# Combine phase reworked to handle two token tiles per step, with deeper rings, split gather semaphores and later stores

A Trainium2 kernel in raw Bass, reviewed for correctness before it was run.

## The reference

~~~python
import numpy as np
import jax
import jax.numpy as jnp
def _softmax(x, axis=-1):
    return jax.nn.softmax(x, axis=axis)
def _gelu(x):
    return jax.nn.gelu(x, approximate=True)
def _silu(x):
    return jax.nn.silu(x)
def _sigmoid(x):
    return jax.nn.sigmoid(x)
def _layernorm(x, axis=-1, eps=1e-05):
    m = jnp.mean(x, axis=axis, keepdims=True)
    v = jnp.var(x, axis=axis, keepdims=True)
    return (x - m) / jnp.sqrt(v + eps)
def _scatter_add(tgt, idx, src, axis=0):
    return tgt.at[idx].add(src)
def _segment_sum(src, seg, n):
    return jax.ops.segment_sum(src, seg, n)
kernel_name = 'mk_sandwich_d1_jaxref_r4_c83c6a'
def setup_inputs(seed: int=0):
    np.random.seed(seed)
    _w = jnp.asarray
    def _L0_attn_setup():
        import jax, jax.numpy as jnp
        import numpy as np
        import math
        D_MODEL = 256
        D_STATE = 16
        D_INNER = 512
        DT_RANK = 64
        DT_MIN, DT_MAX = (0.001, 0.1)
        BATCH, SEQ_LEN = (4, 1024)
        key = jax.random.key(seed)
        k_x, k_wx, k_wdt, k_dt = jax.random.split(key, 4)
        x = jax.random.normal(k_x, (BATCH, SEQ_LEN, D_INNER), dtype=jnp.float32)
        A_log = jnp.log(jnp.tile(jnp.arange(1, D_STATE + 1, dtype=jnp.float32), (D_INNER, 1)))
        D_skip = jnp.ones((D_INNER,), dtype=jnp.float32)
        W_x = jax.random.normal(k_wx, (D_INNER, DT_RANK + 2 * D_STATE), dtype=jnp.float32) / math.sqrt(D_INNER)
        W_dt = jax.random.normal(k_wdt, (DT_RANK, D_INNER), dtype=jnp.float32) / math.sqrt(DT_RANK)
        dt_init = jnp.exp(jax.random.uniform(k_dt, (D_INNER,), dtype=jnp.float32) * (math.log(DT_MAX) - math.log(DT_MIN)) + math.log(DT_MIN))
        b_dt = dt_init + jnp.log(-jnp.expm1(-dt_init))
        return {'x': x, 'A_log': A_log, 'D_skip': D_skip, 'W_x': W_x, 'W_dt': W_dt, 'b_dt': b_dt}
    _L0_attn_in = _L0_attn_setup()
    def _L0_ffn_setup():
        import jax, jax.numpy as jnp
        import numpy as np
        from jax import lax
        DIM = 512
        E = 8
        K = 2
        RANK = 32
        CAP_FACTOR = 1.25
        def gelu(x):
            return jax.nn.gelu(x, approximate=False)
        def _moe_forward(x, gate_w, w1, b1, w2, b2, wd, wu, sw1, sb1, sw2, sb2, swd, swu):
            B, S, D = x.shape
            T = B * S
            cap = max(1, int(T * CAP_FACTOR / E))
            xt = x.reshape(T, D)
            logits = xt @ gate_w
            probs_full = jax.nn.softmax(logits, axis=-1)
            top_p, top_i = lax.top_k(probs_full, K)
            out = jnp.zeros_like(xt)
            for k in range(K):
                e = top_i[:, k]
                w = top_p[:, k]
                onehot = jax.nn.one_hot(e, E, dtype=jnp.int32)
                pos_all = jnp.cumsum(onehot, axis=0) - 1
                pos = jnp.take_along_axis(pos_all, e[:, None], axis=1)[:, 0]
                keep = pos < cap
                pos_c = jnp.where(keep, pos, cap)
                buf = jnp.zeros((E, cap, D), x.dtype).at[e, pos_c].set(xt * keep[:, None].astype(x.dtype), mode='drop')
                h = gelu(jnp.einsum('ecd,edf->ecf', buf, w1) + b1[:, None, :])
                y = jnp.einsum('ecf,efd->ecd', h, w2) + b2[:, None, :]
                a = jnp.einsum('ecr,erd->ecd', gelu(jnp.einsum('ecd,edr->ecr', buf, wd)), wu)
                y = y + a
                tok = y[e, jnp.minimum(pos_c, cap - 1)]
                out = out + tok * keep[:, None].astype(x.dtype) * w[:, None]
            sh = gelu(xt @ sw1 + sb1) @ sw2 + sb2
            sh = sh + gelu(xt @ swd) @ swu
            out = out + 0.2 * sh
            return out.reshape(B, S, D)
        key = jax.random.key(seed)
        ks = jax.random.split(key, 16)
        s = 0.02
        d, h = (DIM, 4 * DIM)
        inp = {'x': jax.random.normal(ks[0], (4, 512, d), dtype=jnp.float32), 'gate_w': jax.random.normal(ks[1], (d, E), dtype=jnp.float32) * s, 'w1': jax.random.normal(ks[2], (E, d, h), dtype=jnp.float32) * s, 'b1': jnp.zeros((E, h), dtype=jnp.float32), 'w2': jax.random.normal(ks[3], (E, h, d), dtype=jnp.float32) * s, 'b2': jnp.zeros((E, d), dtype=jnp.float32), 'wd': jax.random.normal(ks[4], (E, d, RANK), dtype=jnp.float32) * s, 'wu': jax.random.normal(ks[5], (E, RANK, d), dtype=jnp.float32) * s, 'sw1': jax.random.normal(ks[6], (d, h), dtype=jnp.float32) * s, 'sb1': jnp.zeros((h,), dtype=jnp.float32), 'sw2': jax.random.normal(ks[7], (h, d), dtype=jnp.float32) * s, 'sb2': jnp.zeros((d,), dtype=jnp.float32), 'swd': jax.random.normal(ks[8], (d, RANK), dtype=jnp.float32) * s, 'swu': jax.random.normal(ks[9], (RANK, d), dtype=jnp.float32) * s}
        return inp
    _L0_ffn_in = _L0_ffn_setup()
    _d = {'L0_attn_x': _L0_attn_in['x'], 'L0_attn_A_log': _L0_attn_in['A_log'], 'L0_attn_D_skip': _L0_attn_in['D_skip'], 'L0_attn_W_x': _L0_attn_in['W_x'], 'L0_attn_W_dt': _L0_attn_in['W_dt'], 'L0_attn_b_dt': _L0_attn_in['b_dt'], 'L0_ffn_gate_w': _L0_ffn_in['gate_w'], 'L0_ffn_w1': _L0_ffn_in['w1'], 'L0_ffn_b1': _L0_ffn_in['b1'], 'L0_ffn_w2': _L0_ffn_in['w2'], 'L0_ffn_b2': _L0_ffn_in['b2'], 'L0_ffn_wd': _L0_ffn_in['wd'], 'L0_ffn_wu': _L0_ffn_in['wu'], 'L0_ffn_sw1': _L0_ffn_in['sw1'], 'L0_ffn_sb1': _L0_ffn_in['sb1'], 'L0_ffn_sw2': _L0_ffn_in['sw2'], 'L0_ffn_sb2': _L0_ffn_in['sb2'], 'L0_ffn_swd': _L0_ffn_in['swd'], 'L0_ffn_swu': _L0_ffn_in['swu']}
    _x0 = _d['L0_attn_x']
    _d['L0_attn_x'] = jax.random.normal(jax.random.fold_in(jax.random.key(seed), 1), (1, 4096, 512), dtype=_x0.dtype)
    del _x0
    return _d
def reference(L0_attn_x, L0_attn_A_log, L0_attn_D_skip, L0_attn_W_x, L0_attn_W_dt, L0_attn_b_dt, L0_ffn_gate_w, L0_ffn_w1, L0_ffn_b1, L0_ffn_w2, L0_ffn_b2, L0_ffn_wd, L0_ffn_wu, L0_ffn_sw1, L0_ffn_sb1, L0_ffn_sw2, L0_ffn_sb2, L0_ffn_swd, L0_ffn_swu):
    def _L0_attn_ref(x, A_log, D_skip, W_x, W_dt, b_dt):
        import jax, jax.numpy as jnp
        import numpy as np
        import math
        D_MODEL = 256
        D_STATE = 16
        D_INNER = 512
        DT_RANK = 64
        DT_MIN, DT_MAX = (0.001, 0.1)
        BATCH, SEQ_LEN = (4, 1024)
        N = D_STATE
        xp = jnp.einsum('bld,de->ble', x, W_x)
        dt_low = xp[..., :DT_RANK]
        B_proj = xp[..., DT_RANK:DT_RANK + N]
        C_proj = xp[..., DT_RANK + N:]
        dt = jax.nn.softplus(jnp.einsum('blr,rd->bld', dt_low, W_dt) + b_dt)
        A = -jnp.exp(A_log)
        def step(h, inp):
            dt_t, Bp_t, C_t, x_t = inp
            dA = jnp.exp(dt_t[..., None] * A)
            h = dA * h + (dt_t * x_t)[..., None] * Bp_t[:, None, :]
            y = jnp.einsum('bdn,bn->bd', h, C_t)
            return (h, y)
        h0 = jnp.zeros((x.shape[0], D_INNER, N), dtype=x.dtype)
        xs = (jnp.swapaxes(dt, 0, 1), jnp.swapaxes(B_proj, 0, 1), jnp.swapaxes(C_proj, 0, 1), jnp.swapaxes(x, 0, 1))
        _, ys = jax.lax.scan(step, h0, xs)
        y = jnp.swapaxes(ys, 0, 1) + x * D_skip
        return y
    def _L0_ffn_ref(x, gate_w, w1, b1, w2, b2, wd, wu, sw1, sb1, sw2, sb2, swd, swu):
        import jax, jax.numpy as jnp
        import numpy as np
        from jax import lax
        DIM = 512
        E = 8
        K = 2
        RANK = 32
        CAP_FACTOR = 1.25
        def gelu(x):
            return jax.nn.gelu(x, approximate=False)
        def _moe_forward(x, gate_w, w1, b1, w2, b2, wd, wu, sw1, sb1, sw2, sb2, swd, swu):
            B, S, D = x.shape
            T = B * S
            cap = max(1, int(T * CAP_FACTOR / E))
            xt = x.reshape(T, D)
            logits = xt @ gate_w
            probs_full = jax.nn.softmax(logits, axis=-1)
            top_p, top_i = lax.top_k(probs_full, K)
            out = jnp.zeros_like(xt)
            for k in range(K):
                e = top_i[:, k]
                w = top_p[:, k]
                onehot = jax.nn.one_hot(e, E, dtype=jnp.int32)
                pos_all = jnp.cumsum(onehot, axis=0) - 1
                pos = jnp.take_along_axis(pos_all, e[:, None], axis=1)[:, 0]
                keep = pos < cap
                pos_c = jnp.where(keep, pos, cap)
                buf = jnp.zeros((E, cap, D), x.dtype).at[e, pos_c].set(xt * keep[:, None].astype(x.dtype), mode='drop')
                h = gelu(jnp.einsum('ecd,edf->ecf', buf, w1) + b1[:, None, :])
                y = jnp.einsum('ecf,efd->ecd', h, w2) + b2[:, None, :]
                a = jnp.einsum('ecr,erd->ecd', gelu(jnp.einsum('ecd,edr->ecr', buf, wd)), wu)
                y = y + a
                tok = y[e, jnp.minimum(pos_c, cap - 1)]
                out = out + tok * keep[:, None].astype(x.dtype) * w[:, None]
            sh = gelu(xt @ sw1 + sb1) @ sw2 + sb2
            sh = sh + gelu(xt @ swd) @ swu
            out = out + 0.2 * sh
            return out.reshape(B, S, D)
        return _moe_forward(x, gate_w, w1, b1, w2, b2, wd, wu, sw1, sb1, sw2, sb2, swd, swu)
    x = L0_attn_x
    x = x + _layernorm(_L0_attn_ref(_layernorm(x, axis=-1), L0_attn_A_log, L0_attn_D_skip, L0_attn_W_x, L0_attn_W_dt, L0_attn_b_dt), axis=-1)
    x = x + _layernorm(_L0_ffn_ref(_layernorm(x, axis=-1), L0_ffn_gate_w, L0_ffn_w1, L0_ffn_b1, L0_ffn_w2, L0_ffn_b2, L0_ffn_wd, L0_ffn_wu, L0_ffn_sw1, L0_ffn_sb1, L0_ffn_sw2, L0_ffn_sb2, L0_ffn_swd, L0_ffn_swu), axis=-1)
    return x
_drawn_inputs = setup_inputs
def setup_inputs(seed=0):
    import zlib
    import numpy as np
    out = dict(_drawn_inputs(seed))
    spreads = {'L0_attn_D_skip': (1.0, 0.2),
     'L0_ffn_b1': (0.0, 0.1),
     'L0_ffn_b2': (0.0, 0.1),
     'L0_ffn_sb1': (0.0, 0.1),
     'L0_ffn_sb2': (0.0, 0.1)}
    factors = {}
    for name, (base, spread) in spreads.items():
        noise = np.random.default_rng([zlib.crc32(name.encode()), seed]).standard_normal(out[name].shape)
        drawn = base * np.exp(spread * noise) if base else spread * noise
        out[name] = jnp.asarray(drawn.astype(out[name].dtype))
    for name, factor in factors.items():
        out[name] = (out[name] * factor).astype(out[name].dtype)
    return out
~~~

## The kernel before

This version passed the check below.

Parts that the change does not touch are left out, as marked.

~~~python
from contextlib import ExitStack
import concourse.bass as bass
from concourse import mybir
F32 = mybir.dt.float32
F32R = mybir.dt.float32r
I32 = mybir.dt.int32
ALU = mybir.AluOpType
ACT = mybir.ActivationFunctionType
AXX = mybir.AxisListType.X
P = 128
T, D = 4096, 512
NS, RANK = 16, 64
DT = D // P
CH = 512
CT = CH // P
NCH = T // CH
NT = T // P
E, K = 8, 2
CAP = int(T * 1.25 / E)
SLOTS = K * CAP
FF, LR = 4 * D, 32
FC = FF // P
EPS = 1e-5
# ... lines 24 to 52 left out
def prepare(nc, sem, const, x, A_log, D_skip, W_x, W_dt, b_dt, dt_d, dtx_d, bc_d, skip_d):
    ident, A_neg, eps = const["ident"], const["A_neg"], const["eps"]
    NX = RANK + 2 * NS
    with ExitStack() as ctx:
        def sb(name, shape, dt=F32):
            return ctx.enter_context(nc.sbuf_tensor(name, shape, dt))
        def two(name, shape):
            return [sb(f"{name}{q}", shape) for q in range(2)]
        wx = sb("wx", [P, DT, NX])
# ... lines 62 to 75 left out
        psT = [ctx.enter_context(nc.psum_tensor(f"a_psT{q}", [P, CH], F32)) for q in range(2)]
        psX = ctx.enter_context(nc.psum_tensor("a_psX", [P, CH], F32))
        psZ = ctx.enter_context(nc.psum_tensor("a_psZ", [P, DT, CH], F32))
# ... lines 79 to 89 left out
        STORES = 5 * 16
        block = ctx.enter_context(nc.Block("prepare"))
        @block.sync
        def _(sp):
            def load(i, q):
                c = i * 2 + q
                pass_gate(sp, s_xn, (c - 1) * CT, g_sp)
                sp.dma_start(xin[q][:, :, :], x[bass.ds(c * CH, CH), :].rearrange("(t p) d -> p t d", p=P))\
                    .then_inc(s_xin[q], 16)
            def store(i, q):
                c = i * 2 + q
                cols = bass.ds(c * CH, CH)
# ... lines 102 to 116 left out
        def _(pool):
            nc.gpsimd.memset(ident[:, :], 0.0).then_inc(s_ident0, 1)
            nc.gpsimd.memset(eps[:, :], EPS).then_inc(s_eps, 1)
            pool.wait_ge(s_ident0, 1)
            nc.gpsimd.affine_select(out=ident[:, :], in_=ident[:, :], compare_op=ALU.not_equal, fill=1.0,
                                    base=0, pattern=[[-1, P]], channel_multiplier=1).then_inc(s_ident, 1)
            pool.wait_ge(s_w, 64)
            def skip(i, q):
# ... lines 125 to 127 left out
                for t in range(CT):
                    nc.gpsimd.tensor_tensor(sk[q][:, t, :], xn[q][:, t, :], dbc[:, :], ALU.mult).then_inc(s_sk, 1)
            def rest(i, q):
                c = i * 2 + q
                pool.wait_ge(s_d, c + 1)
                nc.gpsimd.tensor_tensor(au[q][:, :, :], au[q][:, :, :], w1[q][:, :, :], ALU.subtract).then_inc(s_n, 1)
                pool.wait_ge(s_a, c + 1)
                pool.wait_ge(s_n, c + 1)
                nc.gpsimd.tensor_tensor(lg[q][:, :, :], rz[q][:, :, :], au[q][:, :, :], ALU.add).then_inc(s_dt, 1)
            staged(pool, (1, skip), (2, rest))
        @block.scalar
        def _(act):
# ... lines 140 to 148 left out
            act.wait_ge(s_w, 64)
            def norm(i, q):
                c = i * 2 + q
                act.wait_ge(s_mv, (c + 1) * CT)
                nc.scalar.activation(sd[q][:, :], mv[q][:, :, 1], ACT.Sqrt, bias=eps[:, :]).then_inc(s_sd, 1)
                act.wait_ge(s_nm, c + 1)
                after(act, s_sk, (c - 1) * CT)
                after(act, s_xT, (c - 1) * DT)
                for t in range(CT):
                    nc.scalar.activation(xn[q][:, t, :], xin[q][:, t, :], ACT.Identity, bias=nmr[q][:, t:t + 1],
                                         scale=rstd[q][:, t:t + 1]).then_inc(s_xn, 1)
            def project(i, q):
                c = i * 2 + q
# ... lines 162 to 165 left out
            def decay(i, q):
# ... lines 167 to 170 left out
                act.wait_ge(s_az, c + 1)
                nc.scalar.activation(au[q][:, :, :], au[q][:, :, :], ACT.Exp, scale=-1.0).then_inc(s_u, 1)
            def log(i, q):
                c = i * 2 + q
# ... lines 175 to 180 left out
        def _(dve):
            dve.wait_ge(s_ea, 1)
            nc.vector.tensor_scalar(A_neg[:, :, :], A_neg[:, :, :], -1.0, None, ALU.mult).then_inc(s_A, 1)
            dve.wait_ge(s_w, 64)
            def stats(i, q):
                c = i * 2 + q
                dve.wait_ge(s_xin[q], (i + 1) * 16)
                for t in range(CT):
                    nc.vector.bn_stats(st[q][:, t, :], xin[q][:, t, :]).then_inc(s_st, 1)
                after(dve, s_sd, c - 1)
                for t in range(CT):
                    pass_gate(dve, s_st, c * CT + t + 1, g_dve)
                    nc.vector.bn_aggr(mv[q][:, t, :], st[q][:, t, :]).then_inc(s_mv, 1)
            def scale(i, q):
                c = i * 2 + q
                dve.wait_ge(s_sd, c + 1)
                after(dve, s_xn, (c - 1) * CT)
                nc.vector.reciprocal(rstd[q][:, :], sd[q][:, :]).then_inc(s_rs, 1)
                dve.wait_ge(s_rs, c + 1)
                dve.wait_ge(s_mv, (c + 1) * CT)
                nc.vector.scalar_tensor_tensor(nmr[q][:, :], mv[q][:, :, 0], -1.0, rstd[q][:, :], ALU.mult, ALU.mult)\
                    .then_inc(s_nm, 1)
            def evacuate(i, q):
                c = i * 2 + q
# ... lines 205 to 216 left out
            def one_plus(i, q):
                c = i * 2 + q
                dve.wait_ge(s_u, c + 1)
                after(dve, s_n, c - 1)
                nc.vector.tensor_scalar(w1[q][:, :, :], au[q][:, :, :], 1.0, None, ALU.add).then_inc(s_w1, 1)
            def logs(i, q):
                c = i * 2 + q
                dve.wait_ge(s_lg, c + 1)
                nc.vector.tensor_scalar(w1[q][:, :, :], w1[q][:, :, :], -1.0, None, ALU.add).then_inc(s_d, 1)
                nc.vector.scalar_tensor_tensor(rz[q][:, :, :], rz[q][:, :, :], 0.0, lg[q][:, :, :], ALU.max, ALU.add)\
                    .then_inc(s_a, 1)
            def product(i, q):
                c = i * 2 + q
                dve.wait_ge(s_dt, c + 1)
                nc.vector.tensor_tensor(dx[q][:, :, :], lg[q][:, :, :], xnT[q][:, :, :], ALU.mult).then_inc(s_dx, 1)
            staged(dve, (2, take_z), (0, stats), (3, product), (1, evacuate), (0, scale), (2, one_plus), (2, logs))
        @block.tensor
# ... lines 234 to 258 left out
def scan(nc, sem, const, x, dt_d, dtx_d, bc_d, skip_d, x1_d):
    ident, A_neg, eps, mv1 = const["ident"], const["A_neg"], const["eps"], const["mv_x1"]
    NU = NS * DT
    NU_, NH_, NP_ = 3, 6, 6
    with ExitStack() as ctx:
        def sb(name, shape, dt=F32):
            return ctx.enter_context(nc.sbuf_tensor(name, shape, dt))
        def two(name, shape):
            return [sb(f"{name}{q}", shape) for q in range(2)]
        dts, dtx = two("dts", [P, DT, CH]), two("dtxs", [P, DT, CH])
# ... lines 269 to 281 left out
        psA = [ctx.enter_context(nc.psum_tensor(f"b_psA{q}", [P, CH], F32)) for q in range(2)]
        psB = [ctx.enter_context(nc.psum_tensor(f"b_psB{q}", [P, CH], F32)) for q in range(2)]
        psY = [ctx.enter_context(nc.psum_tensor(f"b_psY{t}", [P, D], F32)) for t in range(CT)]
# ... lines 285 to 295 left out
        def _(sp):
            def load(i, q):
# ... lines 298 to 308 left out
                sp.dma_start(skp[q][:, :, :], skip_d[rows, :].rearrange("(t p) d -> p t d", p=P))\
                    .then_inc(s_pl[q], 16)
                sp.dma_start(xr[q][:, :, :], x[rows, :].rearrange("(t p) d -> p t d", p=P)).then_inc(s_pl[q], 16)
            def store(i, q):
                c = i * 2 + q
                pass_gate(sp, s_x1, (c + 1) * CT, g_sp)
# ... lines 315 to 322 left out
        def _(act):
            def decay(c, q, k):
                n, d = k // DT, k % DT
                after(act, s_h, c * NU + k - 1)
                nc.scalar.activation(psA[k % 2][:, :], dts[q][:, d, :], ACT.Exp,
                                     scale=A_neg[:, d, n:n + 1]).then_inc(s_dA, 1)
            def keep(c, k):
                act.wait_ge(s_h, c * NU + k + 1)
                nc.scalar.copy(carry[:, k:k + 1], h[(k % NH_)][:, CH - 1:CH]).then_inc(s_ca, 1)
            def std(c):
                act.wait_ge(s_mv, (c + 1) * CT)
                nc.scalar.activation(sd[:, :], mv[:, :, 1], ACT.Sqrt, bias=eps[:, :]).then_inc(s_sd, 1)
            def norm(c, q):
                act.wait_ge(s_nm, c + 1)
                for t in range(CT):
                    nc.scalar.activation(yo[q][:, t, :], ys[:, t, :], ACT.Identity, bias=nmr[:, t:t + 1],
                                         scale=rstd[:, t:t + 1]).then_inc(s_yn, 1)
            act.wait_ge(s_c0, 1)
            def body(i, q):
# ... lines 342 to 358 left out
        def _(dve):
            nc.vector.memset(carry[:, :], 0.0).then_inc(s_c0, 1)
            def drive(c, q, k):
                n, d = k // DT, k % DT
                dve.wait_ge(s_bb, c * NS + n + 1)
                after(dve, s_h, c * NU + k - NU_ + 1)
                nc.vector.tensor_tensor(u[k % NU_][:, :], dtx[q][:, d, :], psB[n % 2][:, :], ALU.mult).then_inc(s_u, 1)
            def recur(c, k):
                g = c * NU + k
# ... lines 368 to 375 left out
                nc.vector.tensor_tensor_scan(h[k % NH_][:, :], psA[k % 2][:, :], u[k % NU_][:, :],
                                             carry[:, k:k + 1], ALU.mult, ALU.add).then_inc(s_h, 1)
            def take(c, q):
                dve.wait_ge(s_pl[q], (c - q) * 16 + 32)
                dve.wait_ge(s_y, (c + 1) * NU)
                after(dve, s_yn, c * CT)
                for t in range(CT):
                    nc.vector.tensor_tensor(ys[:, t, :], psY[t][:, :], skp[q][:, t, :], ALU.add).then_inc(s_ys, 1)
            def stats(c):
                dve.wait_ge(s_ys, (c + 1) * CT)
                for t in range(CT):
                    nc.vector.bn_stats(st[:, t, :], ys[:, t, :]).then_inc(s_st, 1)
            def aggregate(c):
                after(dve, s_sd, c)
                pass_gate(dve, s_st, (c + 1) * CT, g_dve)
                for t in range(CT):
                    nc.vector.bn_aggr(mv[:, t, :], st[:, t, :]).then_inc(s_mv, 1)
            def scale(c):
                dve.wait_ge(s_sd, c + 1)
                after(dve, s_yn, c * CT)
                nc.vector.reciprocal(rstd[:, :], sd[:, :]).then_inc(s_rs, 1)
                dve.wait_ge(s_rs, c + 1)
                nc.vector.scalar_tensor_tensor(nmr[:, :], mv[:, :, 0], -1.0, rstd[:, :], ALU.mult, ALU.mult)\
                    .then_inc(s_nm, 1)
            def residual(c, q):
                dve.wait_ge(s_yn, (c + 1) * CT)
                for t in range(CT):
                    nc.vector.tensor_tensor(yo[q][:, t, :], yo[q][:, t, :], xr[q][:, t, :], ALU.add).then_inc(s_x1, 1)
            def stats_x1(c, q):
                dve.wait_ge(s_x1, (c + 1) * CT)
                for t in range(CT):
                    nc.vector.bn_stats(st2[:, t, :], yo[q][:, t, :]).then_inc(s_st2, 1)
            def aggregate_x1(c):
                pass_gate(dve, s_st2, (c + 1) * CT, g_dve)
                for t in range(CT):
                    nc.vector.bn_aggr(mv2[:, t, :], st2[:, t, :]).then_inc(s_mv2, 1)
                dve.wait_ge(s_mv2, (c + 1) * CT)
                nc.vector.tensor_copy(mv1[:, bass.ds(c * CT, CT), :], mv2[:, :, :]).then_inc(s_mv1, 1)
            def body(i, q):
                c = i * 2 + q
# ... lines 416 to 445 left out
        def _(pool):
            nc.gpsimd.memset(sel[:, :, :], 0.0).then_inc(s_sel0, 1)
            pool.wait_ge(s_sel0, 1)
            nc.gpsimd.affine_select(out=sel[:, :, :], in_=sel[:, :, :], compare_op=ALU.not_equal, fill=1.0,
# ... lines 450 to 490 left out
J = FC + 1
BT = 4
SB = T // (BT * P)
ST = SLOTS // P
EB = ((0, 2), (2, 4), (6, 4))
PIECES = 4 + 2 * FC
RING = 4
FRONT = (2, 6, 10, 14)
PICKED = 4 + 6 * K
LEAD = 3
def experts(nc, sem, const, w, x1_d, xt_d, sh_d, y_d, idx_d):
    ident, eps, mv1 = const["ident"], const["eps"], const["mv_x1"]
    wgt, row_g = const["wgt"], const["row_g"]
    with ExitStack() as ctx:
        def sb(name, shape, dt=F32, where=ctx):
            return where.enter_context(nc.sbuf_tensor(name, shape, dt))
# ... lines 507 to 510 left out
        X = [(sb(f"X{n}h", [P, DT, r], F32R), sb(f"X{n}l", [P, DT, r], F32R)) for n, r in (("a", 512), ("b", 512))]
# ... lines 512 to 525 left out
        OH = sb("OH", [P, K, NT, E], F32, rt)
        RA = sb("RA", [P, K, NT, E], F32, rt)
        RB = sb("RB", [P, K, NT, E], F32, rt)
# ... lines 529 to 535 left out
        psH = [ctx.enter_context(nc.psum_tensor(f"c_psH{q}", [P, 512], F32)) for q in range(2)]
        psT = [ctx.enter_context(nc.psum_tensor(f"c_psT{q}", [P, DT, P], F32)) for q in range(2)]
        psY = [ctx.enter_context(nc.psum_tensor(f"c_psY{t}", [P, D], F32)) for t in range(BT)]
# ... lines 539 to 563 left out
        X_OF = (2, 0, 1)
# ... lines 565 to 586 left out
        SHARED_W = (w["sw1"], w["sw2"], w["swd"], w["swu"])
        y_v = y_d.rearrange("(e p j) d -> e p j d", e=E, j=ST)
        @block.sync
        def _(sp):
# ... lines 591 to 598 left out
            def row_in(b, t):
                at, q = shared(b), t % 2
                pass_gate(sp, s_T, at["t0"] + t - 1, g_sp)
                pass_gate(sp, s_xts[q], (at["th"] + t // 2) * 16, g_sp)
                sp.dma_start(xrow[q][:, :], x1_d[bass.ds(b * (BT * P) + t * P, P), :]).then_inc(s_xrow[q], 16)
            def row_out(b, t):
                q = t % 2
                pass_gate(sp, s_norm, b * BT + t + 1, g_sp)
                sp.dma_start(xt_d[bass.ds(b * (BT * P) + t * P, P), :], xrow[q][:, :]).then_inc(s_xts[q], 16)
            def rows(b):
                for t in range(BT):
                    row_in(b, t)
                    row_out(b, t)
            def store(at, dest):
                for t in range(at["n"]):
                    pass_gate(sp, s_yev, at["t0"] + t + 1, g_sp)
# ... lines 615 to 658 left out
        def _(act):
            def convert(s, w_, used=None):
                _, view, hi, _ = piece(SHARED_W, w_)
                act.wait_ge(s_raw[w_ % RING], (s * (PIECES // RING) + w_ // RING + 1) * 16)
                if used is not None:
                    act.wait_ge(s_mm2, used)
                nc.scalar.copy(hi, view).then_inc(s_whi, 1)
            def convert_chunk(s, j, old=None):
                for w_ in pieces_of(j):
                    convert(s, w_, None if old is None else old["B"] * J + j + 1)
            def normalise(b, t):
# ... lines 670 to 672 left out
                nc.scalar.activation(xrow[t % 2][:, :], xrow[t % 2][:, :], ACT.Identity,
                                     bias=nm1[:, bass.ds(col, 1)], scale=rs1[:, bass.ds(col, 1)]).then_inc(s_norm, 1)
            def x_hi(at, xb, used, t):
                act.wait_ge(s_T, at["t0"] + t + 1)
                if used is not None:
                    after(act, s_mm1, used)
                nc.scalar.copy(X[xb][0][:, :, t * P:(t + 1) * P], psT[t % 2][:, :, :]).then_inc(s_xhi, 1)
            def run(at, b1, logits=False, nxt=None, wset=None, lead=False):
                G, n = at["B"] * J, at["n"]
                for j in range(J):
# ... lines 683 to 692 left out
                    else:
                        if logits and j == 1:
                            act.wait_ge(s_lP, at["B"] + 1)
                        nc.scalar.activation(h32[:, 0:n * P], psH[j % 2][:, 0:n * P], ACT.Gelu,
                                             bias=b1[:, j - 1:j]).then_inc(s_gelu, 1)
                    if nxt and j - 1 in FRONT and FRONT.index(j - 1) < nxt[0]["n"]:
                        x_hi(*nxt[:3], FRONT.index(j - 1))
                    if wset is not None and j >= LEAD:
                        convert_chunk(wset, j - LEAD, at)
                if wset is not None:
                    for j in range(J - LEAD, J):
                        convert_chunk(wset, j, at)
            nc.scalar.activation(rs1[:, :], mv1[:, :, 1], ACT.Sqrt, bias=eps[:, :]).then_inc(s_sd, 1)
            act.wait_ge(s_pad, 2)
            act.wait_ge(s_gin, 16)
            nc.scalar.copy(L1h[:, :, LR:LR + E], graw[:, :, :]).then_inc(s_ghi, 1)
            act.wait_ge(s_nm, 1)
            for t in range(BT):
                normalise(0, t)
# ... lines 712 to 731 left out
            def expert_blocks(e, last=False):
                def nxt(e_, k):
                    return (expert(e_, k), X_OF[k], (expert(e_, k)["B"] - 2) * J, None)
                pass_gate(act, s_gelu, expert(e, 0)["B"] * J, g_act)
                nc.scalar.copy(b1e[:, :], b1T[:, bass.ds(e * FC, FC)]).then_inc(s_b1e, 1)
                act.wait_ge(s_b1e, e + 1)
                run(expert(e, 0), b1e, nxt=nxt(e, 1))
# ... lines 739 to 747 left out
        def _(pool):
            def lows(s, j):
                for w_ in pieces_of(j):
                    _, view, hi, lo = piece(SHARED_W, w_)
                    pool.wait_ge(s_whi, s * PIECES + w_ + 1)
                    nc.gpsimd.tensor_tensor(lo, view, hi.bitcast(F32), ALU.subtract).then_inc(s_wlo, 1)
            def gather(e, k, t):
                at = expert(e, k)
                pass_gate(pool, s_T, at["t0"] + t - 1, g_pool)
                nc.gpsimd.indirect_dma_start(
                    out=xrow[t % 2][:, :], out_offset=None, in_=xt_d[:, :],
                    in_offset=bass.IndirectOffsetOnAxis(ap=idx[:, EB[k][0] + t:EB[k][0] + t + 1], axis=0),
                    bounds_check=T - 1).then_inc(s_xg[t % 2], 16)
            def slots(e):
                pass_gate(pool, s_T, expert(e, 0)["t0"], g_pool)
                pool.dma_start(idx[:, :], idx_d[bass.ds(e * SLOTS, SLOTS), :].rearrange("(p j) o -> p (j o)", j=ST))\
                    .then_inc(s_idx, 16)
                pass_gate(pool, s_idx, (e + 1) * 16, g_pool)
            nc.gpsimd.memzero(L1h[:, :, :]).then_inc(s_pad, 1)
            nc.gpsimd.memzero(L1l[:, :, :]).then_inc(s_pad, 1)
            nc.gpsimd.memset(U[:, :], 1.0).then_inc(s_rc, 1)
            nc.gpsimd.memset(ones[:, :], 1.0).then_inc(s_rc, 1)
            nc.gpsimd.iota(tok[:, :], [[P, NT]], base=0, channel_multiplier=1).then_inc(s_rc, 1)
            nc.gpsimd.memset(zero_i, 0).then_inc(s_rc, 1)
            for e in range(E):
                nc.gpsimd.memset(w8[:, e:e + 1], float(E - e)).then_inc(s_rc, 1)
            pool.wait_ge(s_rc, 4 + E)
            nc.gpsimd.affine_select(out=U[:, :], in_=U[:, :], compare_op=ALU.is_gt, fill=0.0,
# ... lines 776 to 786 left out
            for k in range(K):
                for t in range(NT):
                    nc.gpsimd.indirect_dma_start(
                        out=idx_d[:, :], out_offset=bass.IndirectOffsetOnAxis(ap=row_s[:, k, t:t + 1], axis=0),
                        in_=tok[:, t:t + 1], in_offset=None,
                        bounds_check=E * SLOTS - 1, oob_is_err=False).then_inc(s_sc, 16)
            pool.wait_ge(s_sc, K * NT * 16)
            for q in range(2):
# ... lines 795 to 813 left out
        def _(dve):
            def x_lo(at, xb, t):
                dve.wait_ge(s_xhi, at["t0"] + t + 1)
                cols = slice(t * P, (t + 1) * P)
                nc.vector.tensor_tensor(X[xb][1][:, :, cols], psT[t % 2][:, :, :], X[xb][0][:, :, cols].bitcast(F32),
                                        ALU.subtract).then_inc(s_xlo, 1)
            def run(at, bias_count, logits=False, nxt=None, extra=None):
                G, n = at["B"] * J, at["n"]
                for j in range(J):
# ... lines 823 to 840 left out
                for t in range(n):
                    after(dve, s_yst[t % 2], (at["th"] + t // 2) * 16)
                    nc.vector.tensor_tensor(yst[t % 2][:, :], psY[t][:, :], b2bc[:, :], ALU.add).then_inc(s_yev, 1)
            count = [0]
            def step(ins):
# ... lines 846 to 857 left out
            def router2():
# ... lines 859 to 864 left out
                for k in range(K):
                    step(v.tensor_reduce(wgt[:, k, :], lg[:, :, :], AXX, ALU.max))
                    step(v.tensor_tensor(RB[:, k, :, :], lg[:, :, :], over_e(wgt[:, k, :]), ALU.is_equal))
                    step(v.tensor_tensor(RB[:, k, :, :], RB[:, k, :, :], w8b, ALU.mult))
                    step(v.tensor_reduce(mx[:, k, :], RB[:, k, :, :], AXX, ALU.max))
                    step(v.tensor_tensor(OH[:, k, :, :], RB[:, k, :, :], over_e(mx[:, k, :]), ALU.is_equal))
                    if k + 1 < K:
                        step(v.scalar_tensor_tensor(lg[:, :, :], OH[:, k, :, :], -2.0, lg[:, :, :],
                                                    ALU.mult, ALU.add))
                assert count[0] == PICKED
                dve.wait_ge(s_cum, 1)
                step(v.tensor_copy(RB[:, :, :, :].rearrange("p k t e -> p (k t e)"),
                                   psT[1][:, :, :].rearrange("p a b -> p (a b)")))
                for k in range(K):
                    for e in range(E):
                        step(v.tensor_tensor_scan(RA[:, k, :, e], ones[:, 0:NT], RB[:, k, :, e], 0.0,
                                                  ALU.mult, ALU.add))
                step(v.tensor_tensor(RA[:, :, :, :], RA[:, :, :, :], RB[:, :, :, :], ALU.subtract))
                step(v.tensor_tensor(RA[:, :, :, :].rearrange("p k t e -> p (k t e)"),
                                     RA[:, :, :, :].rearrange("p k t e -> p (k t e)"),
                                     psT[0][:, :, :].rearrange("p a b -> p (a b)"), ALU.add))
                step(v.tensor_tensor(RA[:, :, :, :], RA[:, :, :, :], OH[:, :, :, :], ALU.mult))
                step(v.tensor_reduce(pos[:, :, :].rearrange("p k t -> p (k t)"),
                                     RA[:, :, :, :].rearrange("p k t e -> p (k t) e"), AXX, ALU.add))
                keep, row, far = (RB[:, 0, i * 8:(i + 1) * 8, :].rearrange("p (k a) e -> p k (a e)", k=K)
                                  for i in range(3))
                step(v.tensor_scalar(keep, pos[:, :, :], float(CAP), None, ALU.is_lt))
                step(v.tensor_tensor(wgt[:, :, :], wgt[:, :, :], keep, ALU.mult))
                for k in range(K):
                    step(v.tensor_scalar(row[:, k, :], mx[:, k, :], -float(SLOTS), float(E * SLOTS + k * CAP),
                                         ALU.mult, ALU.add))
                step(v.tensor_tensor(row, row, pos[:, :, :], ALU.add))
                step(v.tensor_tensor(far, row, keep, ALU.mult))
                step(v.tensor_copy(row_g[:, :, :], far))
                step(v.tensor_scalar(far, keep, -float(E * SLOTS), float(E * SLOTS), ALU.mult, ALU.add))
                step(v.tensor_tensor(far, far, row, ALU.add))
                v.tensor_copy(row_s[:, :, :], far).then_inc(s_rows, 1)
            dve.wait_ge(s_sd, 1)
            nc.vector.reciprocal(rs1[:, :], rs1[:, :]).then_inc(s_rs, 1)
            dve.wait_ge(s_rs, 1)
            nc.vector.scalar_tensor_tensor(nm1[:, :], mv1[:, :, 0], -1.0, rs1[:, :], ALU.mult, ALU.mult)\
                .then_inc(s_nm, 1)
            for t in range(BT):
                x_lo(shared(0), 0, t)
# ... lines 909 to 918 left out
            def expert_blocks(e, last=False):
                run(expert(e, 0), (e + 2) * 16, nxt=(expert(e, 1), X_OF[1]))
                run(expert(e, 1), (e + 2) * 16, nxt=(expert(e, 2), X_OF[2]))
                run(expert(e, 2), (e + 2) * 16, nxt=None if last else (expert(e + 1, 0), X_OF[0]))
            with dve.Fori(0, E - 1) as e:
                expert_blocks(e)
            expert_blocks(E - 1, last=True)
        @block.tensor
        def _(pe):
# ... lines 928 to 936 left out
            def products(out, pairs):
                n = 3 * len(pairs)
                i = 0
                for (ah, al), (bh, bl) in pairs:
                    for a, b in ((ah, bh), (ah, bl), (al, bh)):
                        last = nc.tensor.matmul(out, a, b, start=(i == 0), stop=(i == n - 1))
                        i += 1
                return last
            def run(at, xb, s, logits=False, nxt=None):
                G, n = at["B"] * J, at["n"]
                Xh, Xl = X[xb]
# ... lines 948 to 962 left out
                def down(j):
                    if j == 0:
                        after(pe, s_yev, at["t0"])
                    pe.wait_ge(s_hlo, G + j + 1)
                    rows = LR if j == 0 else P
                    wh, wl = (L2h, L2l) if j == 0 else (W2h[:, j - 1, :], W2l[:, j - 1, :])
                    for t in range(n):
                        c = slice(t * P, (t + 1) * P)
                        for i, (a, b) in enumerate(((hh, wh), (hh, wl), (hl, wh))):
                            last = nc.tensor.matmul(psY[t][:, :], a[j % 2][0:rows, c], b[0:rows, :],
                                                    start=(j == 0 and i == 0), stop=(j == J - 1 and i == 2))
                    last.then_inc(s_mm2, 1)
                up(0)
                for j in range(J):
                    if j + 1 < J:
                        up(j + 1)
                    if logits and j == 0:
                        pass_gate(pe, s_lT, at["B"] + 1, g_pe)
                        for t in range(BT):
                            last = nc.tensor.transpose(psH[0][:, t * E:(t + 1) * E],
                                                       h32[LR:LR + E, t * P:(t + 1) * P], ident[LR:LR + E, LR:LR + E])
                        last.then_inc(s_lP, 1)
                    if nxt and j in FRONT and FRONT.index(j) < nxt["n"]:
                        t = FRONT.index(j)
                        turn(nxt, t)
                    down(j)
            for t in range(BT):
                turn(shared(0), t)
            pe.wait_ge(s_bin, 32)
            nc.tensor.transpose(psH[0][:, 0:P], raw[0][:, 0:P], ident[:, :]).then_inc(s_bt, 1)
            nc.tensor.transpose(psH[1][:, 0:FC], raw[1][0:FC, 0:P], ident[0:FC, 0:FC]).then_inc(s_bt, 1)
            pe.wait_ge(s_b1, 2)
            def shared_block(b, q):
                run(shared(b), q, 0, logits=True, nxt=shared(b + 1))
            shared_block(0, 0)
            with pe.Fori(0, SB // 2 - 1) as i:
                shared_block(i * 2 + 1, 1)
                shared_block(i * 2 + 2, 0)
            run(shared(SB - 1), 1, 0, logits=True)
            pe.wait_ge(s_v, PICKED)
            pe.wait_ge(s_rc, 5 + E)
            flat = OH[:, :, :, :].rearrange("p k t e -> p (k t e)")
            nc.tensor.matmul(psT[0][:, :, :].rearrange("p a b -> p (a b)"), U[:, :], flat, start=True, stop=True)
            nc.tensor.matmul(psT[1][:, :, :].rearrange("p a b -> p (a b)"), ones[:, :], flat, start=True, stop=True)\
                .then_inc(s_cum, 1)
            pe.wait_ge(s_rows, 1)
            for t in range(EB[0][1]):
                turn(expert(0, 0), t)
            def expert_blocks(e, last=False):
                run(expert(e, 0), X_OF[0], e + 1, nxt=expert(e, 1))
                run(expert(e, 1), X_OF[1], e + 1, nxt=expert(e, 2))
                run(expert(e, 2), X_OF[2], e + 1, nxt=None if last else expert(e + 1, 0))
            with pe.Fori(0, E - 1) as e:
                expert_blocks(e)
            expert_blocks(E - 1, last=True)
def combine(nc, sem, const, x1_d, sh_d, y_d, out):
    wgt, row_g, eps = const["wgt"], const["row_g"], const["eps"]
    N = 4
    with ExitStack() as ctx:
        def ring(name, shape):
            return [ctx.enter_context(nc.sbuf_tensor(f"{name}{q}", shape, F32)) for q in range(N)]
        y0, y1, shr, x1r = ring("d_y0", [P, D]), ring("d_y1", [P, D]), ring("d_sh", [P, D]), ring("d_x1", [P, D])
        st, mv, sd, rs, nm = (ring(f"d_{n}", [P, k]) for n, k in
                              (("st", 6), ("mv", 2), ("sd", 1), ("rs", 1), ("nm", 1)))
        s_g = [sem(f"d_gathered{q}") for q in range(N)]
        s_l = [sem(f"d_loaded{q}") for q in range(N)]
        s_o = [sem(f"d_stored{q}") for q in range(N)]
        s_a, s_b, s_c, s_st, s_mv, s_sd, s_rs, s_nm, s_n, s_x = (
            sem(f"d_{n}") for n in ("w0y0", "w1y1", "sum", "stats", "meanvar", "std", "rstd", "nmr", "normed", "x2"))
        block = ctx.enter_context(nc.Block("combine"))
        @block.sync
        def _(sp):
            def store(t):
                sp.wait_ge(s_x, t + 1)
                sp.dma_start(out[t * P:(t + 1) * P, :], y0[t % N][:, :]).then_inc(s_o[t % N], 16)
            for t in range(NT):
                q = t % N
                after(sp, s_x, t - N + 1)
                sp.dma_start(shr[q][:, :], sh_d[t * P:(t + 1) * P, :]).then_inc(s_l[q], 16)
                sp.dma_start(x1r[q][:, :], x1_d[t * P:(t + 1) * P, :]).then_inc(s_l[q], 16)
                if t >= 2:
                    store(t - 2)
            store(NT - 2)
            store(NT - 1)
            for q in range(N):
                sp.wait_ge(s_o[q], NT // N * 16)
        @block.gpsimd
        def _(pool):
            for t in range(NT):
                q = t % N
                after(pool, s_o[q], t // N * 16)
                for k, dst in enumerate((y0, y1)):
                    nc.gpsimd.indirect_dma_start(
                        out=dst[q][:, :], out_offset=None, in_=y_d[:, :],
                        in_offset=bass.IndirectOffsetOnAxis(ap=row_g[:, k, t:t + 1], axis=0),
                        bounds_check=E * SLOTS - 1).then_inc(s_g[q], 16)
        @block.scalar
        def _(act):
            def norm(t):
                q = t % N
                act.wait_ge(s_mv, t + 1)
                nc.scalar.activation(sd[q][:, :], mv[q][:, 1:2], ACT.Sqrt, bias=eps[:, :]).then_inc(s_sd, 1)
                act.wait_ge(s_nm, t + 1)
                nc.scalar.activation(y0[q][:, :], y0[q][:, :], ACT.Identity, bias=nm[q][:, :], scale=rs[q][:, :])\
                    .then_inc(s_n, 1)
            for t in range(NT):
                q = t % N
                act.wait_ge(s_g[q], (t // N + 1) * 32)
                nc.scalar.mul(y0[q][:, :], y0[q][:, :], wgt[:, 0, t:t + 1]).then_inc(s_a, 1)
                if t >= 1:
                    norm(t - 1)
            norm(NT - 1)
        @block.vector
        def _(dve):
            v = nc.vector
            def add(t):
                q = t % N
                dve.wait_ge(s_a, t + 1)
                v.scalar_tensor_tensor(y0[q][:, :], y1[q][:, :], wgt[:, 1, t:t + 1], y0[q][:, :], ALU.mult, ALU.add)\
                    .then_inc(s_b, 1)
                dve.wait_ge(s_b, t + 1)
                dve.wait_ge(s_l[q], (t // N + 1) * 32)
                v.scalar_tensor_tensor(y0[q][:, :], shr[q][:, :], 0.2, y0[q][:, :], ALU.mult, ALU.add)\
                    .then_inc(s_c, 1)
                dve.wait_ge(s_c, t + 1)
                v.bn_stats(st[q][:, :], y0[q][:, :]).then_inc(s_st, 1)
                dve.wait_ge(s_st, t + 1)
                v.bn_aggr(mv[q][:, :], st[q][:, :]).then_inc(s_mv, 1)
            def scale(t):
                q = t % N
                dve.wait_ge(s_sd, t + 1)
                v.reciprocal(rs[q][:, :], sd[q][:, :]).then_inc(s_rs, 1)
                dve.wait_ge(s_rs, t + 1)
                v.scalar_tensor_tensor(nm[q][:, :], mv[q][:, 0:1], -1.0, rs[q][:, :], ALU.mult, ALU.mult)\
                    .then_inc(s_nm, 1)
            def residual(t):
                q = t % N
                dve.wait_ge(s_n, t + 1)
                v.tensor_tensor(y0[q][:, :], y0[q][:, :], x1r[q][:, :], ALU.add).then_inc(s_x, 1)
            for t in range(NT):
                add(t)
                if t >= 1:
                    scale(t - 1)
                if t >= 2:
                    residual(t - 2)
            scale(NT - 1)
            residual(NT - 2)
            residual(NT - 1)
_INS = dict(x="L0_attn_x", A_log="L0_attn_A_log", D_skip="L0_attn_D_skip", W_x="L0_attn_W_x", W_dt="L0_attn_W_dt",
            b_dt="L0_attn_b_dt", gate="L0_ffn_gate_w", w1="L0_ffn_w1", b1="L0_ffn_b1", w2="L0_ffn_w2", b2="L0_ffn_b2",
            wd="L0_ffn_wd", wu="L0_ffn_wu", sw1="L0_ffn_sw1", sb1="L0_ffn_sb1", sw2="L0_ffn_sw2", sb2="L0_ffn_sb2",
            swd="L0_ffn_swd", swu="L0_ffn_swu")
def program(nc, a, out):
    with ExitStack() as ctx:
        def sem(name):
            return ctx.enter_context(nc.semaphore(name))
        def dram(name, shape, dt=F32):
            return nc.dram_tensor(name, shape, dt).ap()
        dt_d, dtx_d = dram("dt_d", (DT, P, T)), dram("dtx_d", (DT, P, T))
        bc_d, skip_d = dram("bc_d", (2 * NS, T)), dram("skip_d", (T, D))
        x1_d, xt_d, sh_d = dram("x1_d", (T, D)), dram("xt_d", (T, D)), dram("sh_d", (T, D))
        y_d, idx_d = dram("y_d", (E * SLOTS, D)), dram("idx_d", (E * SLOTS, 1), I32)
        const = {n: ctx.enter_context(nc.sbuf_tensor(n, s, d)) for n, s, d in (
            ("ident", [P, P], F32), ("eps", [P, 1], F32), ("mv_x1", [P, NT, 2], F32),
            ("wgt", [P, K, NT], F32), ("row_g", [P, K, NT], I32))}
        with nc.sbuf_tensor("A_neg", [P, DT, NS], F32) as const["A_neg"]:
            prepare(nc, sem, const, a["x"], a["A_log"], a["D_skip"], a["W_x"], a["W_dt"], a["b_dt"],
                    dt_d, dtx_d, bc_d, skip_d)
            scan(nc, sem, const, a["x"], dt_d, dtx_d, bc_d, skip_d, x1_d)
        experts(nc, sem, const, a, x1_d, xt_d, sh_d, y_d, idx_d)
        combine(nc, sem, const, x1_d, sh_d, y_d, out)
def kernel(**inputs):
    import numpy as np
    import concourse.bacc as bacc
    from concourse.bass_utils import run_bass_kernel_spmd
    nc = bacc.Bacc("TRN2", target_bir_lowering=False, num_devices=1)
    arrays = {short: np.ascontiguousarray(inputs[name]) for short, name in _INS.items()}
    arrays["x"] = arrays["x"].reshape(T, D)
    arrays = {f"in_{short}": v for short, v in arrays.items()}
    aps = {n[3:]: nc.dram_tensor(n, v.shape, F32, kind="ExternalInput").ap() for n, v in arrays.items()}
    out = nc.dram_tensor("out", (T, D), F32, kind="ExternalOutput").ap()
    program(nc, aps, out)
    r = run_bass_kernel_spmd(nc, [arrays], core_ids=[0])
    return r.results[0]["out"].reshape(1, T, D)
~~~

## The change

The last phase gathers each token's two expert rows, weighs them, adds the shared expert output, normalises and adds the residual. The change handles two 128-token tiles as one group, so loads and stores move 256 rows per DMA and the small `Sqrt`, `reciprocal` and `nm` operations cover both tiles. The rings grow to six groups, and stores are issued four groups behind the loads, so the load queue rarely stalls. The two gathers get separate semaphores, so the Scalar engine can start weighing once the first expert's rows land.

~~~diff
--- before.py
+++ after.py
@@ -1016,99 +1016,111 @@
                 expert_blocks(e)
             expert_blocks(E - 1, last=True)
 def combine(nc, sem, const, x1_d, sh_d, y_d, out):
     wgt, row_g, eps = const["wgt"], const["row_g"], const["eps"]
-    N = 4
+    N, G = 6, 2
+    NG = NT // G
     with ExitStack() as ctx:
-        def ring(name, shape):
-            return [ctx.enter_context(nc.sbuf_tensor(f"{name}{q}", shape, F32)) for q in range(N)]
-        y0, y1, shr, x1r = ring("d_y0", [P, D]), ring("d_y1", [P, D]), ring("d_sh", [P, D]), ring("d_x1", [P, D])
-        st, mv, sd, rs, nm = (ring(f"d_{n}", [P, k]) for n, k in
-                              (("st", 6), ("mv", 2), ("sd", 1), ("rs", 1), ("nm", 1)))
-        s_g = [sem(f"d_gathered{q}") for q in range(N)]
-        s_l = [sem(f"d_loaded{q}") for q in range(N)]
-        s_o = [sem(f"d_stored{q}") for q in range(N)]
+        def ring(name, *shape):
+            return [ctx.enter_context(nc.sbuf_tensor(f"d_{name}{q}", [P, G, *shape], F32)) for q in range(N)]
+        y0, y1, shr, x1r = ring("y0", D), ring("y1", D), ring("sh", D), ring("x1", D)
+        st, mv, sd, rs, nm = ring("st", 6), ring("mv", 2), ring("sd"), ring("rs"), ring("nm")
+        s_g0, s_g1, s_l, s_o = ([sem(f"d_{n}{q}") for q in range(N)]
+                                for n in ("first_gathered", "second_gathered", "loaded", "stored"))
         s_a, s_b, s_c, s_st, s_mv, s_sd, s_rs, s_nm, s_n, s_x = (
             sem(f"d_{n}") for n in ("w0y0", "w1y1", "sum", "stats", "meanvar", "std", "rstd", "nmr", "normed", "x2"))
         block = ctx.enter_context(nc.Block("combine"))
         @block.sync
         def _(sp):
-            def store(t):
-                sp.wait_ge(s_x, t + 1)
-                sp.dma_start(out[t * P:(t + 1) * P, :], y0[t % N][:, :]).then_inc(s_o[t % N], 16)
-            for t in range(NT):
-                q = t % N
-                after(sp, s_x, t - N + 1)
-                sp.dma_start(shr[q][:, :], sh_d[t * P:(t + 1) * P, :]).then_inc(s_l[q], 16)
-                sp.dma_start(x1r[q][:, :], x1_d[t * P:(t + 1) * P, :]).then_inc(s_l[q], 16)
-                if t >= 2:
-                    store(t - 2)
-            store(NT - 2)
-            store(NT - 1)
+            def rows(a, g):
+                return a[g * G * P:(g + 1) * G * P, :].rearrange("(t p) d -> p t d", p=P)
+            def store(g):
+                sp.wait_ge(s_x, (g + 1) * G)
+                sp.dma_start(rows(out, g), y0[g % N][:, :, :]).then_inc(s_o[g % N], 16)
+            for g in range(NG):
+                q = g % N
+                after(sp, s_x, (g - N + 1) * G)
+                sp.dma_start(shr[q][:, :, :], rows(sh_d, g)).then_inc(s_l[q], 16)
+                sp.dma_start(x1r[q][:, :, :], rows(x1_d, g)).then_inc(s_l[q], 16)
+                if g >= N - 2:
+                    store(g - N + 2)
+            for g in range(NG - N + 2, NG):
+                store(g)
             for q in range(N):
-                sp.wait_ge(s_o[q], NT // N * 16)
+                sp.wait_ge(s_o[q], len(range(q, NG, N)) * 16)
         @block.gpsimd
         def _(pool):
-            for t in range(NT):
-                q = t % N
-                after(pool, s_o[q], t // N * 16)
-                for k, dst in enumerate((y0, y1)):
-                    nc.gpsimd.indirect_dma_start(
-                        out=dst[q][:, :], out_offset=None, in_=y_d[:, :],
-                        in_offset=bass.IndirectOffsetOnAxis(ap=row_g[:, k, t:t + 1], axis=0),
-                        bounds_check=E * SLOTS - 1).then_inc(s_g[q], 16)
+            for g in range(NG):
+                q = g % N
+                after(pool, s_o[q], g // N * 16)
+                for k, (dst, s_g) in enumerate(((y0, s_g0), (y1, s_g1))):
+                    for t in range(G):
+                        nc.gpsimd.indirect_dma_start(
+                            out=dst[q][:, t, :], out_offset=None, in_=y_d[:, :],
+                            in_offset=bass.IndirectOffsetOnAxis(ap=row_g[:, k, g * G + t:g * G + t + 1], axis=0),
+                            bounds_check=E * SLOTS - 1).then_inc(s_g[q], 16)
         @block.scalar
         def _(act):
-            def norm(t):
-                q = t % N
-                act.wait_ge(s_mv, t + 1)
-                nc.scalar.activation(sd[q][:, :], mv[q][:, 1:2], ACT.Sqrt, bias=eps[:, :]).then_inc(s_sd, 1)
-                act.wait_ge(s_nm, t + 1)
-                nc.scalar.activation(y0[q][:, :], y0[q][:, :], ACT.Identity, bias=nm[q][:, :], scale=rs[q][:, :])\
-                    .then_inc(s_n, 1)
-            for t in range(NT):
-                q = t % N
-                act.wait_ge(s_g[q], (t // N + 1) * 32)
-                nc.scalar.mul(y0[q][:, :], y0[q][:, :], wgt[:, 0, t:t + 1]).then_inc(s_a, 1)
-                if t >= 1:
-                    norm(t - 1)
-            norm(NT - 1)
+            def weigh(g):
+                q = g % N
+                act.wait_ge(s_g0[q], (g // N + 1) * G * 16)
+                for t in range(G):
+                    nc.scalar.mul(y0[q][:, t, :], y0[q][:, t, :], wgt[:, 0, g * G + t:g * G + t + 1]).then_inc(s_a, 1)
+            def norm(g):
+                q = g % N
+                act.wait_ge(s_mv, (g + 1) * G)
+                nc.scalar.activation(sd[q][:, :], mv[q][:, :, 1], ACT.Sqrt, bias=eps[:, :]).then_inc(s_sd, 1)
+                act.wait_ge(s_nm, g + 1)
+                for t in range(G):
+                    nc.scalar.activation(y0[q][:, t, :], y0[q][:, t, :], ACT.Identity, bias=nm[q][:, t:t + 1],
+                                         scale=rs[q][:, t:t + 1]).then_inc(s_n, 1)
+            for g in range(NG):
+                weigh(g)
+                if g >= 1:
+                    norm(g - 1)
+            norm(NG - 1)
         @block.vector
         def _(dve):
             v = nc.vector
-            def add(t):
-                q = t % N
-                dve.wait_ge(s_a, t + 1)
-                v.scalar_tensor_tensor(y0[q][:, :], y1[q][:, :], wgt[:, 1, t:t + 1], y0[q][:, :], ALU.mult, ALU.add)\
-                    .then_inc(s_b, 1)
-                dve.wait_ge(s_b, t + 1)
-                dve.wait_ge(s_l[q], (t // N + 1) * 32)
-                v.scalar_tensor_tensor(y0[q][:, :], shr[q][:, :], 0.2, y0[q][:, :], ALU.mult, ALU.add)\
-                    .then_inc(s_c, 1)
-                dve.wait_ge(s_c, t + 1)
-                v.bn_stats(st[q][:, :], y0[q][:, :]).then_inc(s_st, 1)
-                dve.wait_ge(s_st, t + 1)
-                v.bn_aggr(mv[q][:, :], st[q][:, :]).then_inc(s_mv, 1)
-            def scale(t):
-                q = t % N
-                dve.wait_ge(s_sd, t + 1)
+            def add(g):
+                q = g % N
+                dve.wait_ge(s_g1[q], (g // N + 1) * G * 16)
+                for t in range(G):
+                    dve.wait_ge(s_a, g * G + t + 1)
+                    v.scalar_tensor_tensor(y0[q][:, t, :], y1[q][:, t, :], wgt[:, 1, g * G + t:g * G + t + 1],
+                                           y0[q][:, t, :], ALU.mult, ALU.add).then_inc(s_b, 1)
+                dve.wait_ge(s_l[q], (g // N + 1) * 32)
+                for t in range(G):
+                    dve.wait_ge(s_b, g * G + t + 1)
+                    v.scalar_tensor_tensor(y0[q][:, t, :], shr[q][:, t, :], 0.2, y0[q][:, t, :], ALU.mult, ALU.add)\
+                        .then_inc(s_c, 1)
+                for t in range(G):
+                    dve.wait_ge(s_c, g * G + t + 1)
+                    v.bn_stats(st[q][:, t, :], y0[q][:, t, :]).then_inc(s_st, 1)
+                for t in range(G):
+                    dve.wait_ge(s_st, g * G + t + 1)
+                    v.bn_aggr(mv[q][:, t, :], st[q][:, t, :]).then_inc(s_mv, 1)
+            def scale(g):
+                q = g % N
+                dve.wait_ge(s_sd, g + 1)
                 v.reciprocal(rs[q][:, :], sd[q][:, :]).then_inc(s_rs, 1)
-                dve.wait_ge(s_rs, t + 1)
-                v.scalar_tensor_tensor(nm[q][:, :], mv[q][:, 0:1], -1.0, rs[q][:, :], ALU.mult, ALU.mult)\
+                dve.wait_ge(s_rs, g + 1)
+                v.scalar_tensor_tensor(nm[q][:, :], mv[q][:, :, 0], -1.0, rs[q][:, :], ALU.mult, ALU.mult)\
                     .then_inc(s_nm, 1)
-            def residual(t):
-                q = t % N
-                dve.wait_ge(s_n, t + 1)
-                v.tensor_tensor(y0[q][:, :], y0[q][:, :], x1r[q][:, :], ALU.add).then_inc(s_x, 1)
-            for t in range(NT):
-                add(t)
-                if t >= 1:
-                    scale(t - 1)
-                if t >= 2:
-                    residual(t - 2)
-            scale(NT - 1)
-            residual(NT - 2)
-            residual(NT - 1)
+            def residual(g):
+                q = g % N
+                for t in range(G):
+                    dve.wait_ge(s_n, g * G + t + 1)
+                    v.tensor_tensor(y0[q][:, t, :], y0[q][:, t, :], x1r[q][:, t, :], ALU.add).then_inc(s_x, 1)
+            for g in range(NG):
+                add(g)
+                if g >= 1:
+                    scale(g - 1)
+                if g >= 2:
+                    residual(g - 2)
+            scale(NG - 1)
+            residual(NG - 2)
+            residual(NG - 1)
 _INS = dict(x="L0_attn_x", A_log="L0_attn_A_log", D_skip="L0_attn_D_skip", W_x="L0_attn_W_x", W_dt="L0_attn_W_dt",
             b_dt="L0_attn_b_dt", gate="L0_ffn_gate_w", w1="L0_ffn_w1", b1="L0_ffn_b1", w2="L0_ffn_w2", b2="L0_ffn_b2",
             wd="L0_ffn_wd", wu="L0_ffn_wu", sw1="L0_ffn_sw1", sb1="L0_ffn_sb1", sw2="L0_ffn_sw2", sb2="L0_ffn_sb2",
             swd="L0_ffn_swd", swu="L0_ffn_swu")
~~~

## The check

The check is the build for the chip, then a run in the instruction-level simulator with its race detector on. The run must end, and the outputs must be finite and agree with the reference within bounds. The ways it can end:

A. it passes
B. a data race: two accesses to the same memory (SBUF, PSUM or DRAM) that nothing orders, a PSUM bank conflict among them
C. a semaphore race: a wait that different increments can meet, or an increment or clear that is not ordered with a wait and can change what the wait sees
D. deadlock or hang: instructions wait on each other for ever, whether the build finds the cycle, the simulator stops, or the run times out
E. NaN or inf turns up in an output or on the way
F. wrong values: finite, but they differ from the reference by more than the check allows
G. a read of memory that was never written or still holds another tile's data, or an access out of bounds
H. the build refuses the kernel: no space, an operand or instruction that the hardware rules do not allow, or a check of the builder such as low-precision accumulation
I. the chip stops the program with an error

## The review, before the run

With `N, G = 6, 2` and `NT = 32`, `NG` is 16 and group g uses slot g % 6. Only `combine` changes.

**Space and names.** Four large rings of six `[P, 2, 512]` fp32 tiles take 4 × 6 × 4 KiB = 96 KiB per partition. The constants add little, and the experts' tensors are released by their own `ExitStack`. The SBUF page puts the usable space at about 208 KiB. Tensor names such as `d_y00` and `d_y10` stay distinct. Semaphores in this phase go from 22 to 34 and `program` holds all phases' semaphores at once. The omitted lines hide the exact count.

**y0 and y1 gathers.** Pool issues two gathers into `y0` on `s_g0[q]`, then two into `y1` on `s_g1[q]`, so each semaphore gains 32 per use. ACT waits `(g // N + 1) * G * 16` on `s_g0`, and DVE waits the same on `s_g1`. Both are full totals, so partial DMA completions cannot satisfy them. DVE no longer learns of `y1` through ACT, but its own `s_g1` wait covers it.

**Slot reuse by gathers.** `after(pool, s_o[q], g // N * 16)` demands that group g−6 be stored. That store waited for `(g + 1) * G` on `s_x`, after every DVE and ACT use of `y0` and `y1`. The next round's increments therefore follow both gather waits.

**shr and x1r.** Each group adds 32 to `s_l[q]`, and DVE waits `(g // N + 1) * 32`, covering both loads before `add` and the later `residual`. Reloading waits `after(sp, s_x, (g - N + 1) * G)`, exactly the count after `residual(g−6)`.

**Stores.** In-loop stores at g = 4..15 cover groups 0..11, and the tail `range(NG - N + 2, NG)` covers 12..15. Final `s_o` counts are 3, 3, 3, 3, 2, 2 times 16, which `len(range(q, NG, N))` gives. The old `NT // N` form would have been wrong for a non-dividing ring.

**Liveness.** SP at trip g waits for `residual(g−4)`, which DVE reaches on its trip g−2. That needs loads and gathers only up to g−2, and those loads are already issued. Pool's gather of g−2 needs the store of g−8, issued on SP trip g−4. ACT runs `weigh(g)` before `norm(g−1)`, matching DVE's `add(g)`, `scale(g−1)`, `residual(g−2)`. No cycle appears.

**DVE chain.** `add` waits per tile on `s_a`, `s_b`, `s_c` and `s_st` at `g * G + t + 1`. Each of these counters is fed by one engine in program order, so an intermediate value identifies its tile. The read-after-write pairs on `y0` and `st` each have their wait. The `mv` read in `scale` is ordered through `s_mv` and `s_sd`, and `rs` through `s_rs`.

**Small-buffer reuse.** `sd[q]` is rewritten after ACT's own earlier `s_nm` wait, which follows the reciprocal. `rs` and `nm` are rewritten after `residual(g−6)` has waited for both `s_n` counts. `mv` is rewritten after DVE saw `s_sd` for the earlier group, and its read in `scale` is covered by the `s_n` waits of `residual(g−6)`, which follow ACT's `s_nm` wait.

**ACT in-place normalise.** It waits `s_mv >= (g + 1) * G`, so both tiles' `bn_stats` reads are finished, and `s_nm >= g + 1` for scale and bias.

**Layouts.** `rows` maps tile t and partition p to row `(g*G + t)*P + p`. The gathers and weights use column `g * G + t`, so the pairing matches. Strided `mv[q][:, :, 1]` and 3-D rearranged DMAs already appear in `prepare`.

**Numerics.** The arithmetic is the same per tile, with unchanged epsilon and 0.2 factor.

**Least trust.** The gather destination `dst[q][:, t, :]` is a strided slice with an offset, where earlier gathers filled whole tiles. Its partition step is one tensor row and each row is contiguous, so it should be accepted. The larger footprint also covers more of the experts' old memory, which relies on that phase finishing its DMAs.

Chances: A 89%, B 3%, C 2%, D 1%, E 0.5%, F 1%, G 0.5%, H 2.5%, I 0.5%.

Forecast: A

## The result

The version passed the check.

## Which parts matter

Each of these was run through the same check:

- the change without its part at lines 1078 to 1110 (from `def add(t):`) of the kernel before: was refused by the build ("AssertionError: The free dimension size must not exceed 512 due to a hardware restriction. /   line 1139, in program: combine(nc, sem, const, x1_d, sh_d, y_d, out) /   line 1081, in combine: @block.vector")

## Why

The version passed, so every access in `combine` was ordered well enough for the race detector, and the outputs were within bounds. The code gives the reasons below. Only one run with a part left out is shown, and every slip named below without reference to it is not run.

**Two gather semaphores.** Each slot use adds 2 × 16 = 32 to `s_g0[q]` and 32 to `s_g1[q]`. ACT waits `act.wait_ge(s_g0[q], (g // N + 1) * G * 16)` before weighing `y0`, and DVE waits the same total on `s_g1[q]` before reading `y1`. Each wait asks for everything issued so far on that semaphore. Had both gathers stayed on one semaphore with ACT waiting for 32 of 64, `y1` completions could have filled the count while `y0` was still in flight.

**Slot reuse.** Pool's `after(pool, s_o[q], g // N * 16)` makes group g's gathers follow the store of group g−6. That store waited for `s_x` at `(g - 5) * G`, after the last DVE and ACT use of that slot. SP's `after(sp, s_x, (g - N + 1) * G)` requires, before the reload of `shr` and `x1r`, that `residual(g−6)` is complete. SP has already met that condition by then: on the trip before, `store(g−5)` waited for `s_x` at `(g - 4) * G`, so with this store schedule the wait adds no further ordering, and asking for one tile less would not free the slot early.

**Store schedule.** In-loop stores cover groups 0 to 11, and `range(NG - N + 2, NG)` covers 12 to 15. Slots 0 to 3 get three stores and slots 4 and 5 get two, which `len(range(q, NG, N)) * 16` states exactly. The old `NT // N * 16` would ask for 80 where at most 48 arrive, so SP would wait for ever. The old two-store tail would leave groups 12 and 13 unstored.

**Deferred stores cannot block.** At trip g SP issues the loads of g, then waits for `residual(g−4)`, which DVE performs on its trip g−2. That trip needs ACT's results, loads already issued, and gathers whose slot was freed by the store of g−8, issued on SP trip g−4.

**DVE chain.** `s_a`, `s_b`, `s_c` and `s_st` each rise by one per tile from one engine, so `g * G + t + 1` names the tile. ACT's in-place normalise waits `s_mv` at `(g + 1) * G`, which follows both `bn_stats` reads of `y0`.

**Sizes.** The run that kept the old vector code from `def add(t):` on was refused: "The free dimension size must not exceed 512 due to a hardware restriction." With the new rings, `y0[q][:, :]` spans 2 × 512 = 1024 elements per partition. The message does not name the instruction. `bn_stats` is a likely candidate: `prepare` passes whole three-dimensional tiles to elementwise vector instructions (their declarations are left out, but `scan` holds the matching data in `dts` tiles of 4 × 512), while each `bn_stats` printed in `prepare` and `scan` takes a slice of one token tile. In the changed code each `bn_stats` takes `y0[q][:, t, :]`, exactly 512 elements.

That run stopped at build, so it shows the old vector code could not stay with the new tile shape but tests none of the new code's waits. The evidence does not settle which waits are indispensable, whether the deeper ring is faster, or how much SBUF and how many semaphores remained free.

## On a chip

No chip run is shown, so timing and accuracy on hardware stay open. The Trainium skill's page "DMA: Bandwidth & Descriptors" says a DMA's completion increments arrive engine by engine and only the full count means the data landed; the code waits for full totals, but real completion orders were not exercised. The skill's page "ScalarE: Activation LUTs" gives `Sqrt` a loose error budget, so the normalisation's accuracy would have to be measured on a chip.

## The review in hindsight

The forecast was right. What decided it was counting values trip by trip: 32 per use on `s_g0` and `s_g1`, stores 0 to 11 in the loop and 12 to 15 in the tail, final counts 3, 3, 3, 3, 2, 2, and SP's wait on `residual(g−4)` traced to DVE trip g−2.

There is one real gap. For a build refusal the review weighed space, names and the gather destination `dst[q][:, t, :]`, but never asked whether an instruction limits its free size. The change doubles each tile to `[P, 2, 512]`, and the run with the old vector code shows a 512 limit that the doubled tile breaks. The changed vector code answers it, since each of its large operands is one 512-wide slice, as in `v.bn_stats(st[q][:, t, :], y0[q][:, t, :])`; the review's paragraph on the DVE chain read those loops for their semaphores and did not mention operand sizes. The chosen place of least trust, the strided gather destination, gave no trouble.

Reuse of `st[q]` was also left unsaid. It is safe: `bn_aggr` raises `s_mv`, ACT waits for that before raising `s_sd`, and DVE waits on `s_sd` in `scale` long before the slot returns.

## What to carry to other kernels

When a change groups several tiles into one buffer, check each instruction's size limit against the new shape: here the old vector code, whose whole-tile operands had grown to 1024 elements, was refused, and the code with per-tile slices of 512 built. Recount every wait in the new unit and for each slot separately when the ring depth does not divide the trip count. Where one DMA semaphore would mix transfers and an engine is to start on one set before the others have landed, give each set its own semaphore and wait for its full total, since the Trainium skill's page "DMA: Bandwidth & Descriptors" says partial counts do not tell which bytes have landed.
